# A change to a kernel

A Trainium2 kernel in raw Bass. Each change is traced through the code before it is run; then its result is given, and at the end why.

## The inputs

From the reference program:

~~~python
kernel_name = 'mk_xattn_ffn_d2_seqx_r8_2a8dde'
~~~

The reference program's inputs, by name, type and shape:

~~~text
x: float32 [2, 512, 128]
ctx_1024: float32 [2, 154, 128]
mask_BxS2_bk0: bool [2, 154]
L0_xattn_Wq: float32 [128, 128]
L0_xattn_bq: float32 [128]
L0_xattn_Wk: float32 [128, 128]
L0_xattn_bk: float32 [128]
L0_xattn_Wv: float32 [128, 128]
L0_xattn_bv: float32 [128]
L0_xattn_Wo: float32 [128, 128]
L0_xattn_bo: float32 [128]
L0_xattn_gamma: float32 [128]
L0_xattn_beta: float32 [128]
L0_ffn_wf: float32 [128, 128]
L0_ffn_uf: float32 [128, 128]
L0_ffn_bf: float32 [128]
L0_ffn_wi: float32 [128, 128]
L0_ffn_ui: float32 [128, 128]
L0_ffn_bi: float32 [128]
L0_ffn_wc: float32 [128, 128]
L0_ffn_uc: float32 [128, 128]
L0_ffn_bc: float32 [128]
L0_ffn_wo: float32 [128, 128]
L0_ffn_uo: float32 [128, 128]
L0_ffn_bo: float32 [128]
L0_ffn_in_c: float32 [128]
L1_xattn_Wq: float32 [128, 128]
L1_xattn_bq: float32 [128]
L1_xattn_Wkv: float32 [128, 256]
L1_xattn_bkv: float32 [256]
L1_xattn_Wo: float32 [128, 128]
L1_xattn_bo: float32 [128]
L1_ffn_Wg: float32 [128, 8]
L1_ffn_bg: float32 [8]
L1_ffn_W1: float32 [8, 128, 256]
L1_ffn_b1: float32 [8, 256]
L1_ffn_W2: float32 [8, 256, 128]
L1_ffn_b2: float32 [8, 128]
~~~

## The kernel

This version passes the check below. Parts that the changes do not touch are left out, as marked.

~~~python
from contextlib import ExitStack
import concourse.bass as bass
from concourse import mybir
P = 128
NB = 2
NJ = 4
T = NJ * P
TK = 154
KB = 32
TKP = P + KB
KR = TK - P
H = 16
HD = P // H
HG = 4
HQ = H // HG
GW = 32
# ... lines 17 to 23 left out
QK_SCALE = float(HD) ** -0.5
SLOTS = ((0, 0), (0, 1), (1, 0), (1, 1), (0, 2), (2, 0))
ROW_MASK = len(SLOTS) * HD
# ... lines 27 to 41 left out
R_BK0, R_BV0, R_BV1 = R_BG + E, R_BG + E + P, R_BG + E + 2 * P
N_ROWS = R_BV1 + P
LN_X, LN_R, LN_X1, LN_X2, LN_X3 = range(5)
N_LN = 5
NJ_DVE = 2
T_NORM0, T_NORM1, T_NORM2, T_NORM3, T_TURN, T_PROJ, T_IN, T_GATE, T_PICK, T_COMB = range(10)
UNIT_PE = {1: (0, T_NORM0), 3: (0, T_NORM1), 4: (0, T_NORM2), 5: (0, T_NORM3), 7: (0, T_TURN), 9: (0, T_PROJ),
           11: (1, T_NORM0), 13: (0, T_IN), 15: (0, T_GATE), 18: (1, T_NORM1), 19: (0, T_COMB), 21: (1, T_NORM2)}
UNIT_ACT = {8: (0, T_PROJ), 13: (0, T_IN), 15: (0, T_GATE), 20: (0, T_COMB)}
UNIT_DVE = {1: (0, T_NORM0), 3: (0, T_NORM1), 4: (0, T_NORM2), 5: (0, T_NORM3), 9: (0, T_PROJ), 11: (1, T_NORM0),
            12: (0, T_IN), 15: (0, T_GATE), 16: (0, T_PICK), 18: (1, T_NORM1), 21: (1, T_NORM2)}
TAIL_PE = {1: T_TURN, 2: T_PROJ, 4: T_IN, 5: T_GATE, 7: T_COMB}
TAIL_ACT = {1: T_PROJ, 4: T_IN, 5: T_GATE, 7: T_COMB}
# ... lines 55 to 61 stand in the diff
        def sb(name, shape, dt=F32):
            return ctx.enter_context(nc.sbuf_tensor(name, shape, dt))
        bank = [ctx.enter_context(nc.psum_tensor(f"bank{i}", [P, 512], F32)) for i in range(8)]
        def sem(name):
            return ctx.enter_context(nc.semaphore(name))
        x_t = sb("x_t", [P, NB, NJ, P])
        ctx_t = sb("ctx_t", [P, NB, TKP])
        ctx_rep = sb("ctx_rep", [P, NB, HG, KB])
        mask_u = sb("mask_u", [1, NB, TKP], U8)
        mask_b = sb("mask_b", [1, NB, TKP], BF16)
        wc_s = sb("wc_s", [P, 4 * P])
        w0_s = sb("w0_s", [P, 2 * P])
        wf_s = sb("wf_s", [P, 8 * P])
# ... lines 75 to 89 left out
        ones_b = sb("ones_b", [3, T], BF16)
# ... lines 91 to 111 left out
        k0_e = sb("k0_e", [P, NB, 2, P])
        v0 = sb("v0", [P, NB, 2, P + 1])
        kv0 = sb("kv0", [P, NB, P + 1])
        a_n = sb("a_n", [P, NB, NJ, P])
        y_t = sb("y_t", [P, NB, NJ, P])
        x_beta = sb("x_beta", [P, NB, NJ, P])
        a_f = sb("a_f", [P, NB, T])
        q_m = sb("q_m", [P, NB, T])
        q_e = sb("q_e", [P, NB, T])
        q0 = sb("q0", [P, NB, T])
        den = q_e
        rden = q_m
        r_t = sb("r_t", [P, NB, NJ, P])
# ... lines 125 to 131 stand in the diff
        cell = y_t[:].rearrange("p b j d -> p b (j d)")
        uo_half = sb("uo_half", [P, P])
        h_f = cell
        x2 = x_t
        x2_bo = x_beta
        s_n = a_n
        s_f = a_f
        q1 = q_m
        q_r1 = q_e
        hid_h = sb("hid_h", [P, NB * 3, T], F32R)
        hid_l = sb("hid_l", [P, NB * 3, T], F32R)
        q_part = g_act[:, 0].bitcast(BF16).rearrange("p s (b t) -> p b s t", b=NB)
        q_stack = sb("q_stack", [P, H, T], BF16)
        k1 = g_act[:, 0, 1, 0:NB * TKP].rearrange("p (b k) -> p b k", b=NB)
        k_r1 = g_act[:, 0, 2, 0:NB * TKP].rearrange("p (b k) -> p b k", b=NB)
# ... lines 147 to 164 stand in the diff
        x3 = r_t
        e_n = z_n
        e_f = z_f
        e_h = sb("e_h", [P, NB, T], F32R)
        e_l = sb("e_l", [P, NB, T], F32R)
        logit = sb("logit", [P, NB, NJ, E])
        top_v = sb("top_v", [P, NB, NJ, E])
        top_i = sb("top_i", [P, NB, NJ, E], U32)
        top_f = sb("top_f", [P, NB, NJ, E])
        gap = sb("gap", [P, NB, NJ])
        gap_e = sb("gap_e", [P, NB, NJ])
        gap_1 = sb("gap_1", [P, NB, NJ])
        w_top = sb("w_top", [P, NB, 2, NJ])
        hit1 = sb("hit1", [P, NB, NJ, E])
        hit2 = sb("hit2", [P, NB, NJ, E])
        hit1w = sb("hit1w", [P, NB, NJ, E])
        hit2w = sb("hit2w", [P, NB, NJ, E])
        comb = sb("comb", [P, NB, NJ, E])
        comb_r = sb("comb_r", [P, NB, NJ, E])
        comb_part = sb("comb_part", [P, NB, NJ, 3, E], BF16)
# ... lines 185 to 191 stand in the diff
        ld_x = [sem(f"ld_x{b}") for b in range(NB)]
        ld_ctx = sem("ld_ctx")
        ld_row = sem("ld_row")
        ld_col = sem("ld_col")
        ld_mask = sem("ld_mask")
        ld_b2 = sem("ld_b2")
        ld_w0 = sem("ld_w0")
        ld_wf = sem("ld_wf")
        ld_w3 = sem("ld_w3")
        ld_w1 = sem("ld_w1")
        ld_w2 = sem("ld_w2")
        pool_step = sem("pool_step")
        consts_ready = sem("consts_ready")
        dve_step = sem("dve_step")
        eps_ready = sem("eps_ready")
        ones_ready = sem("ones_ready")
        bq0_ready = sem("bq0_ready")
        v_pad = sem("v_pad")
        v_ready = sem("v_ready")
        k1_ready = sem("k1_ready")
        den_ready = sem("den_ready")
        rden_ready = sem("rden_ready")
        b2_ready = sem("b2_ready")
        pad_ready = sem("pad_ready")
        mask_ready = sem("mask_ready")
        ctx_rep_ready = sem("ctx_rep_ready")
        var_ready = sem("var_ready")
        mean_ready = sem("mean_ready")
        rstd_ready = sem("rstd_ready")
        mean_rstd_ready = sem("mean_rstd_ready")
        ctx_a_mm = sem("ctx_a_mm")
        ctx_b_mm = sem("ctx_b_mm")
        k1_mm = sem("k1_mm")
# ... lines 225 to 228 left out
        v1_ready = sem("v1_ready")
# ... lines 230 to 260 left out
        s_ready = sem("s_ready")
        s_ready_act = sem("s_ready_act")
        s_tr = sem("s_tr")
        s_f_ready = sem("s_f_ready")
        q1_mm = sem("q1_mm")
        q_parts = sem("q_parts")
        q_stacked = [sem(f"q_stacked{b}") for b in range(NB)]
        score_mm = sem("score_mm")
        max_taken = sem("max_taken")
        nm_parts = sem("nm_parts")
        nm_tr = sem("nm_tr")
        nm_f_ready = sem("nm_f_ready")
# ... lines 273 to 286 stand in the diff
        o_f_ready = sem("o_f_ready")
        att1_mm = sem("att1_mm")
        x2_bo_ready = sem("x2_bo_ready")
        x3_ready = sem("x3_ready")
        w_hi = sem("w_hi")
        w_lo = sem("w_lo")
        e_ready = sem("e_ready")
        e_tr = sem("e_tr")
        e_f_ready = sem("e_f_ready")
        e_h_ready = sem("e_h_ready")
        e_l_ready = sem("e_l_ready")
        logit_mm = sem("logit_mm")
# ... lines 299 to 317 left out
        UPB = H + HQ
        UNITS = [(hq, i) for hq in range(HQ) for i in range(HG + 1)]
        UNITS_ALL = NB * UPB
# ... lines 321 to 328 left out
        ITEMS = []
        for n in range(END[0][0], len(GROUPS)):
            ITEMS.append(n)
            for b in range(NB):
                for k in range(2):
                    if n + 1 == END[b][k] + 3:
                        ITEMS.append((b, k))
        ITEMS.append((1, 1))
        ALONE = 7
        PER_UNIT = {u: 1 + (u % 2 if u < UPB else 0) for u in range(UNITS_ALL)}
        def items_after(u):
            lo = ALONE + sum(PER_UNIT[v] for v in range(u)) if u >= 0 else 0
# ... lines 341 to 365 stand in the diff
            for b in range(NB):
                sp.dma_start(x_t[:, b], x[b].rearrange("(p j) d -> p j d", j=NJ)).then_inc(ld_x[b], 16)
            sp.dma_start(row[:], rows.partition_broadcast(P)).then_inc(ld_row, 16)
            sp.dma_start(w0_s[:], w_l0).then_inc(ld_w0, 16)
            sp.dma_start(wf_s[:], w_ffn).then_inc(ld_wf, 16)
            sp.dma_start(w3_s[:], w_l1).then_inc(ld_w3, 16)
            for p in range(3):
                sp.dma_start(b2_s[p * E:(p + 1) * E], b2).then_inc(ld_b2, 16)
            sp.dma_start(w1_s[:], w1.rearrange("e d h -> d e h")).then_inc(ld_w1, 16)
            sp.wait_ge(mask_ready, 1)
            for b in range(NB):
                sp.dma_start(q_stack[BP * b + ROW_MASK:BP * b + ROW_MASK + 1],
                             ones_b[0:1, :].rearrange("p (o t) -> p o t", o=1).broadcast_to([1, H, T]))\
                  .then_inc(q_stacked[b], 16)
                sp.dma_start(k_stack[BP * b + ROW_MAX:BP * b + ROW_MAX + 3],
                             ones_b[:, 0:TKP].rearrange("p (o t) -> p o t", o=1).broadcast_to([3, H, TKP]))\
                  .then_inc(k_stacked[b], 16)
            sp.wait_ge(k_parts, 1)
            for b in range(NB):
                for s, (_, kp) in enumerate(SLOTS):
                    sp.dma_start(k_stack[BP * b + HD * s:BP * b + HD * s + HD], k_part[:, b, kp])\
                      .then_inc(k_stacked[b], 16)
                sp.dma_start(k_stack[BP * b + ROW_MASK:BP * b + ROW_MASK + 1],
                             mask_b[0:1, b:b + 1, :].broadcast_to([1, H, TKP])).then_inc(k_stacked[b], 16)
            for b in range(NB):
                for part in range(3):
                    sp.wait_ge(q_parts, 3 * b + part + 1)
                    for s, (qp, _) in enumerate(SLOTS):
                        if qp == part:
                            sp.dma_start(q_stack[BP * b + HD * s:BP * b + HD * s + HD], q_part[:, b, qp])\
# ... lines 396 to 406 left out
        def _(pool):
            steps = [0]
            def link(ins):
                steps[0] += 1
                ins.then_inc(pool_step, 1)
                pool.wait_ge(pool_step, steps[0])
# ... lines 413 to 427 left out
            def weight_lo(k):
# ... lines 429 to 431 left out
                pool.tensor_tensor(lo[:, s], w[:, s], h[:, s].bitcast(F32), ALU.subtract).then_inc(w_lo, 1)
            def add_rows(dst, src, off, b, done):
                v = row[:, off:off + P].rearrange("p (o d) -> p o d", o=1).broadcast_to([P, NJ, P])
                pool.tensor_tensor(dst[:, b], src[:, b], v, ALU.add).then_inc(done, 1)
# ... lines 436 to 439 left out
                pool.wait_ge(ld_x[b], 16)
                add_rows(x_beta, x_t, R_BETA, b, x_beta_ready)
            pool.wait_ge(k1_ready, 1)
            link(pool.tensor_copy(k_part[:, :, 0], k1[:]))
            link(pool.tensor_tensor(k_r1[:], k1[:], k_part[:, :, 0], ALU.subtract))
            link(pool.tensor_copy(k_part[:, :, 1], k_r1[:]))
            pool.tensor_tensor(k_part[:, :, 2], k_r1[:], k_part[:, :, 1], ALU.subtract).then_inc(k_parts, 1)
            for b in range(NB):
                rstd_of(LN_R, b)
            for b in range(NB):
                rstd_of(LN_X1, b)
            pool.wait_ge(v_pad, 1)
# ... lines 452 to 470 stand in the diff
            pool.wait_ge(w_lo, 4)
            pool.dma_start(w2_s[:], w2.rearrange("e (c p) d -> p e c d", p=P)).then_inc(ld_w2, 16)
            for b in range(NB):
                rstd_of(LN_X2, b)
            for b in range(NB):
                add_rows(x2_bo, x2, R_BO1, b, x2_bo_ready)
            def rows_of(k):
                return ident[0:3 * E, k * E:(k + 1) * E].rearrange("p (e o) -> p e o", o=1)\
                    .broadcast_to([3 * E, E, P])
            link(pool.tensor_tensor(pick_e[:], rows_of(0), rows_of(1), ALU.add))
            link(pool.tensor_tensor(pick_e[:], pick_e[:], rows_of(2), ALU.add))
            pool.wait_ge(ld_b2, 48)
            link(pool.tensor_copy(b2_part[:, 0], b2_s[:]))
            link(pool.tensor_tensor(b2_r[:], b2_s[:], b2_part[:, 0], ALU.subtract))
            link(pool.tensor_copy(b2_part[:, 1], b2_r[:]))
            pool.tensor_tensor(b2_part[:, 2], b2_r[:], b2_part[:, 1], ALU.subtract).then_inc(b2_ready, 1)
            for k in range(4, 8):
                weight_lo(k)
            def hidden_lo(b, e):
                for c in range(HC):
                    if not lo_on_pool(b * E + e, c):
                        continue
                    g = (b * E + e) * HC + c
                    pool.wait_ge(hid_hi[c], b * E + e + 1)
                    if g >= NH:
                        pool.wait_ge(y_mm, (g - NH) // HC + 1)
                    pool.tensor_tensor(hid_l[:, g % NH], hid[:, g % NH], hid_h[:, g % NH].bitcast(F32),
                                       ALU.subtract).then_inc(hid_lo_pool, 1)
# ... lines 499 to 515 stand in the diff
                hidden_lo(0, e)
            for e in range(E):
                hidden_lo(1, e)
        @block.scalar
        def _(act):
            act.dma_start(ctx_t[:, :, 0:TK], ctxt).then_inc(ld_ctx, 16)
            act.dma_start(wc_s[:], w_ctx).then_inc(ld_ctx, 16)
            act.dma_start(col[:], cols).then_inc(ld_col, 16)
            act.dma_start(mask_u[:, :, 0:TK], mask).then_inc(ld_mask, 16)
            def copy_out(src, dst, ready, n, done):
                act.wait_ge(ready, n)
                nc.scalar.activation(dst, src, ACT.Copy).then_inc(done, 1)
            def weight_hi(k):
# ... lines 529 to 531 left out
                nc.scalar.activation(h[:, s], w[:, s], ACT.Copy).then_inc(w_hi, 1)
            def values_out(b):
                act.wait_ge(v0_ready, b + 1)
                nc.scalar.activation(v1[:, b, 0], bank[b][:, 2 * P:3 * P], ACT.Copy)
                nc.scalar.activation(v1[:, b, 1], bank[2 + b][:, 2 * P:3 * P], ACT.Copy).then_inc(v1_ready, 1)
# ... lines 537 to 542 left out
            def key_exp(b):
                act.wait_ge(k0_neg, b + 1)
                nc.scalar.activation(k0_e[:, b], k0_m[:, b], ACT.Exp).then_inc(k0_exp, 1)
# ... lines 546 to 578 left out
            nc.scalar.activation(uo_half[:], wf_s[:, 7 * P:8 * P], ACT.Copy, scale=0.5).then_inc(uo_ready, 1)
# ... lines 580 to 588 left out
            for step in range(NB):
                bias = gate0 if step == 0 else gate1
                for g in range(3):
# ... lines 592 to 594 left out
                    nc.scalar.activation(g_act[:, step, g], bank[3 * step + g][:], ACT.Tanh,
# ... lines 596 to 598 left out
                nc.scalar.activation(h_f[:, b], bank[b][:], ACT.Tanh, bias=col[:, C_BOF:C_BOF + 1],
                                     scale=1.0).then_inc(h_act, 1)
            for b in range(NB):
                normalise(LN_X2, b, lambda b, j: x2[:, b, j], s_n, s_ready_act)
                copy_out(bank[2 + b][:], s_f[:, b], s_tr, b + 1, s_f_ready)
            for k in range(4, 8):
                weight_hi(k)
            def max_out(b, k):
                n = 3 * HALVES[k][1]
                if b == 1:
                    act.wait_ge(nm_stacked[0][k], 16)
                src = bank[TB[ITEMS.index((b, k)) % 2]]
                copy_out(src[0:n, 0:T // 2].bitcast(BF16), nm_f[k][:], nm_tr, 2 * b + k + 1, nm_f_ready)
# ... lines 612 to 631 stand in the diff
                if piece == T_PROJ:
                    copy_out(first, o_f[:, b], o_tr, b + 1, o_f_ready)
                elif piece == T_IN:
                    copy_out(first, e_h[:, b], e_tr, b + 1, e_h_ready)
                    nc.scalar.activation(e_f[:, b], first, ACT.Copy).then_inc(e_f_ready, 1)
                elif piece == T_GATE:
                    act.wait_ge(gap_ready, b + 1)
                    nc.scalar.activation(gap_e[:, b], gap[:, b], ACT.Exp).then_inc(gap_exp, 1)
                elif piece == T_COMB:
                    copy_out(bank[TB[0]][0:3 * E, 0:T // 2].bitcast(BF16), comb_f[:, b], comb_tr, b + 1,
                             comb_f_ready)
            def spread_comb(n):
# ... lines 644 to 647 left out
                nc.scalar.activation(comb_b[:, n % NCB], bank[XP[b][1]][:], ACT.Copy).then_inc(comb_b_ready, 1)
            def hidden(n):
                b, e = divmod(n, E)
                for c in range(HC):
                    g = n * HC + c
                    act.wait_ge(h1_mm, g + 1)
                    if g >= NH:
                        act.wait_ge(y_mm, (g - NH) // HC + 1)
                        n_pool, n_dve = lo_counts(g - NH + 1)
                        act.wait_ge(hid_lo_pool, n_pool)
                        if n_dve:
                            act.wait_ge(hid_lo_dve, n_dve)
                    v = e * HC + c
                    nc.scalar.activation(hid[:, g % NH], bank[RING[g % 4]][:], ACT.Relu,
                                         bias=col[:, C_B1 + v:C_B1 + v + 1], scale=1.0).then_inc(hid_full, 1)
            def hidden_hi(n):
                g = n * HC + 1
                act.wait_ge(weighted, g + 1)
                nc.scalar.activation(hid_h[:, g % NH], hid[:, g % NH], ACT.Copy).then_inc(hid_hi[1], 1)
            act.wait_ge(q_stacked[1], 16 * (len(SLOTS) + 1))
# ... lines 668 to 675 stand in the diff
                            max_out(*ITEMS[i])
                if u == UNITS_ALL + 2:
                    hidden(0)
                m, late = divmod(u - LAG - 1, HG + 1)
                if late == HG and m >= 0:
                    group_out(m)
                if u - UPB in UNIT_ACT:
                    tail(*UNIT_ACT[u - UPB])
            for n in range(NB * E + 1):
                if n < NB * E:
                    spread_comb(n)
                    if n > 0:
# ... lines 688 to 700 left out
        def _(pe):
# ... lines 702 to 806 left out
            def max_turn(b, k):
                pe.wait_ge(nm_parts, 2 * b + k + 1)
                nm_ps = bank[TB[ITEMS.index((b, k)) % 2]][0:3 * HALVES[k][1], 0:T // 2].bitcast(BF16)
# ... lines 810 to 827 left out
            def st(u):
                b, n = divmod(u, UPB)
                hq, i = UNITS[n]
                pe.wait_ge(nm_stacked[b][0], 16)
                if hq * HG + (i if i < HG else HG - 1) >= HALVES[1][0]:
# ... lines 833 to 835 left out
                else:
                    pe.wait_ge(prob_ready, u - 3)
                o = bank[RING[u % 4]]
                if i < HG:
                    last = pe.matmul(o[:], k_stack[BP * b:BP * b + ROWS_ALL, hq * HG + i, 0:P],
                                     q_stack[BP * b:BP * b + ROWS_ALL, hq * HG + i], start=True, stop=True)
                else:
                    for g in range(HG):
                        last = pe.matmul(o[KB * g:KB * g + KB], k_stack[BP * b:BP * b + ROWS_ALL, hq * HG + g, P:TKP],
                                         q_stack[BP * b:BP * b + ROWS_ALL, hq * HG + g], start=True, stop=True)
                last.then_inc(st_mm, 1)
            def pv(u):
                b, n = divmod(u, UPB)
# ... lines 849 to 869 stand in the diff
                if piece <= T_NORM3:
                    hq = piece - T_NORM0
                    pe.wait_ge(o_ev_ready, b * HQ + hq + 1)
                    if b == 1 and hq < 3:
                        pe.wait_ge((o_f_ready, gap_ready, comb_f_ready)[hq], 1)
                    if b == 0 and hq == 0:
                        pe.wait_ge(max_taken, len(GROUPS))
# ... lines 877 to 883 stand in the diff
                    last.then_inc(o_turned, 1)
                elif piece == T_TURN:
                    pe.wait_ge(o_ready, b + 1)
                    transposes(first, o_t[:, b], o_tr)
                elif piece == T_PROJ:
                    pe.wait_ge(o_f_ready, b + 1)
                    for j in range(NJ):
                        last = pe.matmul(second[:, j * P:(j + 1) * P], o_f[:, b, j * P:(j + 1) * P],
                                         w3_s[:, P:2 * P], start=True, stop=True)
# ... lines 893 to 899 stand in the diff
                    for j in range(NJ):
                        last = pe.matmul(second[:, j * E:(j + 1) * E], e_f[:, b, j * P:(j + 1) * P],
                                         w3_s[:, 2 * P:2 * P + E], start=True, stop=True)
                    last.then_inc(logit_mm, 1)
                elif piece == T_COMB:
                    pe.wait_ge(comb_ready, b + 1)
                    pe.wait_ge(e_l_ready, b + 1)
                    comb_ps = first[0:3 * E, 0:T // 2].bitcast(BF16)
                    for j in range(NJ):
                        last = pe.transpose(comb_ps[:, j * P:(j + 1) * P], comb_part[:, b, j], ident_b[:])
                    last.then_inc(comb_tr, 1)
            def comb_spread(n):
                b, e = divmod(n, E)
                if e == 0:
                    pe.wait_ge(comb_f_ready, b + 1)
                    pe.wait_ge(o_ev_ready, NB * HQ)
# ... lines 916 to 919 left out
            def up(n):
# ... lines 921 to 923 left out
                for c in range(HC):
                    g = n * HC + c
                    if g == 0:
                        pe.wait_ge(prob_ready, UNITS_ALL)
# ... lines 928 to 935 left out
            def down(n):
# ... lines 937 to 942 left out
                for c in range(HC):
                    g = n * HC + c
                    pe.wait_ge(hid_hi[c], n + 1)
                    n_pool, n_dve = lo_counts(g + 1)
                    pe.wait_ge(hid_lo_pool, n_pool)
                    if n_dve:
                        pe.wait_ge(hid_lo_dve, n_dve)
                    hh, hl = hid_h[:, g % NH], hid_l[:, g % NH]
# ... lines 951 to 967 left out
            for u in range(-1, UNITS_ALL + LAG):
                if 0 <= u < UNITS_ALL:
                    st(u)
                if u == UNITS_ALL + 2:
# ... lines 972 to 974 left out
                if u < UNITS_ALL:
                    for i in items_after(u):
                        item(i)
                if u - UPB in UNIT_PE:
                    tail(*UNIT_PE[u - UPB])
# ... lines 980 to 997 left out
        def _(dve):
            steps = [0]
            def link(ins):
                steps[0] += 1
                ins.then_inc(dve_step, 1)
                dve.wait_ge(dve_step, steps[0])
            def ln_stats(n, b, src):
# ... lines 1005 to 1010 left out
                dve.tensor_scalar(vare[:, n, b], mv[:, n, b, :, 1], EPS_LN, None, ALU.add).then_inc(var_ready, 1)
                dve.tensor_scalar(neg_mean[:, n, b], mv[:, n, b, :, 0], -1.0, None, ALU.mult).then_inc(mean_ready, 1)
            def ln_apply(n, b, src, dst, tiles=NJ):
                dve.wait_ge(rstd_ready, n * NB + b + 1)
                for j in range(tiles):
                    last = dve.scalar_tensor_tensor(out=dst[:, b, j], in0=src[:, b, j], scalar=mv[:, n, b, j, 0:1],
                                                    in1=rstd[:, n, b, j:j + 1].broadcast_to([P, P]),
                                                    op0=ALU.subtract, op1=ALU.mult)
                return last
            def by_tile(ap):
                return ap.rearrange("p (j d) -> p j d", j=NJ)
            dve.memset(ctx_t[:, :, TK:TKP], 0.0).then_inc(pad_ready, 1)
            dve.memset(eps_den[:], EPS_DEN).then_inc(eps_ready, 1)
# ... lines 1024 to 1030 stand in the diff
            for g in range(HG):
                last = dve.tensor_copy(ctx_rep[:, :, g], ctx_t[:, :, P:TKP])
            last.then_inc(ctx_rep_ready, 1)
            dve.wait_ge(ld_x[1], 16)
            ln_stats(LN_X, 1, x_t[:, 1])
# ... lines 1036 to 1045 stand in the diff
               .then_inc(mask_ready, 1)
            dve.wait_ge(ld_row, 16)
            def keys_values(b):
                dve.wait_ge(ctx_a_mm, b + 1)
                dve.tensor_tensor(k0_b[:, b, 0], bank[b][:, 0:P], row[:, R_BK0:R_BK0 + P], ALU.add)
                dve.wait_ge(ctx_b_mm, b + 1)
                link(dve.tensor_tensor(k0_b[:, b, 1], bank[2 + b][:, 0:P], row[:, R_BK0:R_BK0 + P], ALU.add))
                dve.tensor_scalar(k0_m[:, b], k0_b[:, b], 0.0, None, ALU.min).then_inc(k0_neg, 1)
                dve.tensor_tensor(v0[:, b, 0, 0:P], bank[b][:, P:2 * P], row[:, R_BV0:R_BV0 + P], ALU.add)
                dve.tensor_tensor(v0[:, b, 1, 0:P], bank[2 + b][:, P:2 * P], row[:, R_BV0:R_BV0 + P],
                                  ALU.add).then_inc(v0_ready, 1)
            def keys_phi(b):
                dve.wait_ge(k0_exp, b + 1)
                dve.scalar_tensor_tensor(out=k0[:, b], in0=k0_b[:, b], scalar=1.0, in1=k0_e[:, b],
                                         op0=ALU.add, op1=ALU.max).then_inc(k0_ready, 1)
# ... lines 1061 to 1063 left out
            def queries_phi(b):
                dve.wait_ge(q0_exp, b + 1)
                dve.scalar_tensor_tensor(out=q0[:, b], in0=bank[6 + b][:], scalar=bq0_1[:], in1=q_e[:, b],
                                         op0=ALU.add, op1=ALU.max).then_inc(q0_ready, 1)
# ... lines 1068 to 1089 left out
            dve.tensor_tensor(gate0[:, 2:3], bank[1][:, 2:3], col[:, C_BC:C_BC + 1], ALU.add)
            dve.tensor_scalar(gate0[:, 0:1], bank[1][:, 0:1], col[:, C_BF:C_BF + 1], 0.5, ALU.add, ALU.mult)
            dve.tensor_scalar(gate0[:, 1:2], bank[1][:, 1:2], col[:, C_BI:C_BI + 1], 0.5, ALU.add, ALU.mult)
# ... lines 1093 to 1099 left out
            for j in range(NJ):
                last = dve.scalar_tensor_tensor(out=r_t[:, 0, j], in0=bank[4][:, j * P:(j + 1) * P],
                                                scalar=mv[:, LN_R, 0, j, 0:1], in1=gamma[:, j],
                                                op0=ALU.subtract, op1=ALU.mult)
# ... lines 1104 to 1106 left out
            for j in range(NJ):
                last = dve.scalar_tensor_tensor(out=x1[:, 0, j], in0=r_t[:, 0, j],
                                                scalar=rstd[:, LN_R, 0, j:j + 1], in1=x_beta[:, 0, j],
                                                op0=ALU.mult, op1=ALU.add)
# ... lines 1111 to 1113 left out
            link(dve.tensor_tensor(r_t[:, 1], y_t[:, 1], gamma, ALU.mult))
            dve.wait_ge(x_beta_ready, 2)
            link(dve.tensor_tensor(x1[:, 1], r_t[:, 1], x_beta[:, 1], ALU.add))
# ... lines 1117 to 1119 left out
            for step in range(NB):
                dve.wait_ge(gates_act, 3 * step + 1)
                if step == 0:
                    dve.tensor_scalar(g_f[:, 0], g_act[:, 0, 0], 1.0, c0_half[:], ALU.add, ALU.mult)
                else:
                    dve.scalar_tensor_tensor(out=g_f[:, 1], in0=g_act[:, 1, 0], scalar=1.0, in1=cell[:, 0],
                                             op0=ALU.add, op1=ALU.mult)
                dve.wait_ge(gates_act, 3 * step + 3)
                link(dve.scalar_tensor_tensor(out=g_i[:, step], in0=g_act[:, step, 1], scalar=1.0,
                                              in1=g_act[:, step, 2], op0=ALU.add, op1=ALU.mult))
                dve.scalar_tensor_tensor(out=cell[:, step], in0=g_i[:, step], scalar=0.5 if step == 0 else 1.0,
                                         in1=g_f[:, step], op0=ALU.mult, op1=ALU.add).then_inc(cell_ready, 1)
                dve.wait_ge(cell_ready, step + 1)
            for b in range(NB):
                dve.wait_ge(h_tr, b + 1)
                dve.tensor_tensor(x2[:, b], by_tile(bank[6 + b][:]), x1[:, b], ALU.add).then_inc(x2_ready, 1)
# ... lines 1136 to 1139 left out
            for b in range(NB):
                dve.wait_ge(q1_mm, b + 1)
                link(dve.tensor_scalar(q1[:, b], bank[4 + b][:], col[:, C_BQ1:C_BQ1 + 1], QK_SCALE, ALU.add,
                                       ALU.mult))
                dve.tensor_copy(q_part[:, b, 0], q1[:, b]).then_inc(q_parts, 1)
                dve.wait_ge(q_parts, 3 * b + 1)
                link(dve.tensor_tensor(q_r1[:, b], q1[:, b], q_part[:, b, 0], ALU.subtract))
                dve.tensor_copy(q_part[:, b, 1], q_r1[:, b]).then_inc(q_parts, 1)
                dve.wait_ge(q_parts, 3 * b + 2)
                dve.tensor_tensor(q_part[:, b, 2], q_r1[:, b], q_part[:, b, 1], ALU.subtract).then_inc(q_parts, 1)
            def maximum(n):
                b, k, j, h0, nh = GROUPS[n]
                dve.wait_ge(score_mm, n + 1)
                src = bank[bank_of(n)][:, 0:nh * TK]
                dve.tensor_reduce(nmax[:, b, j, h0:h0 + nh], src.rearrange("p (h k) -> p h k", k=TK),
                                  AX.X, ALU.max, negate=True).then_inc(max_taken, 1)
                if n + 1 == END[b][k]:
                    h0, nh = HALVES[k]
                    whole, rest, part = nmax[:, b, :, h0:h0 + nh], nm_r1[:, b, :, h0:h0 + nh], nm_part[k][:, b]
                    dve.wait_ge(max_taken, n + 1)
                    link(dve.tensor_copy(part[:, :, 0], whole))
# ... lines 1161 to 1197 stand in the diff
                        dve.wait_ge(o_normed, (b + 1) * HQ)
                        dve.memset(o_done[:], 0.0).then_inc(o_ready, 1)
                elif piece == T_PROJ:
                    dve.wait_ge(att1_mm, b + 1)
                    dve.wait_ge(x2_bo_ready, b + 1)
                    dve.tensor_tensor(x3[:, b], by_tile(second[:]), x2_bo[:, b], ALU.add).then_inc(x3_ready, 1)
                    dve.wait_ge(x3_ready, b + 1)
                    ln_stats(LN_X3, b, x3[:, b])
                elif piece == T_IN:
                    ln_apply(LN_X3, b, x3, e_n).then_inc(e_ready, 1)
                elif piece == T_GATE:
                    dve.wait_ge(e_f_ready, b + 1)
                    dve.tensor_tensor(e_l[:, b], first[:], e_h[:, b].bitcast(F32), ALU.subtract)\
# ... lines 1211 to 1213 left out
                    link(dve.tensor_tensor(logit[:, b], second[:, 0:NJ * E].rearrange("p (j e) -> p j e", j=NJ),
                                           bg, ALU.add))
# ... lines 1216 to 1218 left out
                    dve.tensor_tensor(gap[:, b], top_v[:, b, :, 1], top_v[:, b, :, 0], ALU.subtract)\
# ... lines 1220 to 1224 left out
                elif piece == T_PICK:
# ... lines 1226 to 1234 left out
                    link(dve.tensor_scalar(gap_1[:, b], gap_e[:, b], 1.0, None, ALU.add))
# ... lines 1236 to 1239 left out
                    link(dve.tensor_tensor(comb[:, b], hit1w[:, b], hit2w[:, b], ALU.add))
                    link(dve.tensor_copy(comb_part[:, b, :, 0], comb[:, b]))
                    link(dve.tensor_tensor(comb_r[:, b], comb[:, b], comb_part[:, b, :, 0], ALU.subtract))
                    link(dve.tensor_copy(comb_part[:, b, :, 1], comb_r[:, b]))
                    dve.tensor_tensor(comb_part[:, b, :, 2], comb_r[:, b], comb_part[:, b, :, 1],
                                      ALU.subtract).then_inc(comb_ready, 1)
            def hidden(n):
                for c in range(HC):
                    g = n * HC + c
                    h = hid[:, g % NH]
# ... lines 1250 to 1252 left out
                    if c == 0:
                        dve.wait_ge(weighted, g + 1)
                        dve.tensor_copy(hid_h[:, g % NH], h).then_inc(hid_hi[0], 1)
            def hidden_lo(n):
                for c in range(HC):
                    if not lo_on_pool(n, c):
                        g = n * HC + c
                        dve.wait_ge(hid_hi[c], n + 1)
                        dve.tensor_tensor(hid_l[:, g % NH], hid[:, g % NH], hid_h[:, g % NH].bitcast(F32),
                                          ALU.subtract).then_inc(hid_lo_dve, 1)
            def finish(k):
                b, tiles, to = OUT[k]
                dve.wait_ge(y_tr, k + 1)
                dve.tensor_tensor(res[:, b, tiles], by_tile(bank[to][:])[:, tiles], x3[:, b, tiles], ALU.add)\
                   .then_inc(res_ready, 1)
            dve.tensor_copy(iota_f[:], iota_u[:])
# ... lines 1269 to 1278 stand in the diff
                            maximum(ITEMS[i])
                if u - UPB in UNIT_DVE:
                    tail(*UNIT_DVE[u - UPB])
            tail(1, T_NORM3)
            for n in range(NB * E + 1):
                if n < NB * E:
                    hidden(n)
                if n >= 1:
                    hidden_lo(n - 1)
                if n in TAIL_DVE:
                    tail(1, TAIL_DVE[n])
                if n == E + 3:
# ... lines 1291 to 1293 left out
def kernel(**inputs):
# ... lines 1295 to 1298 left out
    def by_feature(m):
        return m.reshape(m.shape[:-1] + (H, HD)).swapaxes(-1, -2).reshape(m.shape)
# ... lines 1301 to 1303 left out
    laid = {
# ... lines 1305 to 1307 left out
        "w_ctx": np.concatenate([a["L0_xattn_Wk"].T, a["L0_xattn_Wv"].T, wv1, by_feature(wk1)], axis=1),
        "w_l0": np.concatenate([a["L0_xattn_Wq"].T, a["L0_xattn_Wo"].T], axis=1),
        "w_ffn": np.concatenate([a["L0_ffn_" + n].T for n in W_FFN], axis=1),
# ... lines 1311 to 1325 left out
    args.append(nc.dram_tensor("out_x", (NB, T, P), F32, kind="ExternalOutput").ap())
# ... lines 1327 to 1329 left out
~~~

## The check

Each version is built for the chip and then run in the instruction-level simulator with its race detector on. The run must end, and the outputs must be finite and agree with the reference within bounds. A version can fail by a data race, a semaphore race, a deadlock, NaN or inf, wrong values, a read of memory that it has not written, or a refusal by the build. The simulator fills memory that was never written with NaN and refuses most reads of bytes that still belong to an earlier tile.

## Change 1, to the kernel above

~~~diff
--- before.py
+++ after.py
@@ -55,7 +55,6 @@
 TAIL_DVE = {1: T_PROJ, 2: T_IN, 4: T_GATE, 5: T_PICK}
 TAIL_LN = 2
 LN_X3_UNIT = 10
-SPLIT = (("AP", "--", "AP", "AP", "--"), ("AP", "--", "AP", "--", "AP"))
 LAG = 4
 def two_blocks(nc, x, ctxt, mask, w_ctx, w_l0, w_ffn, w_l1, cols, rows, w1, w2, b2, out):
     with ExitStack() as ctx:
@@ -125,7 +124,9 @@
         x1 = sb("x1", [P, NB, NJ, P])
         z_n = a_n
         z_f = q0
-        g_act = sb("g_act", [P, NB, 3, T])
+        NPR = 2 * (HG + 1)
+        prob = sb("prob", [P, NPR, T])
+        g_act = prob[:, 0:NB * 3].rearrange("p (b g) t -> p b g t", b=NB)
         g_f = q_m
         g_i = q_e
         u_f = g_act[:, :, 0]
@@ -147,18 +148,13 @@
         k_part = g_act[:, 1, 1].bitcast(BF16)[:, 0:NB * 3 * TKP].rearrange("p (b s k) -> p b s k", b=NB, s=3)
         k_stack = sb("k_stack", [P, H, TKP], BF16)
         v1 = k0_m
-        v1f = k0_e
-        v_a = sb("v_a", [P, NB, HQ, HG, HG * GW], F32R)
-        v_b = sb("v_b", [P, NB, HQ, HG * GW], F32R)
+        v_a = sb("v_a", [P, NB, H, GW])
+        v_b = sb("v_b", [P, NB, HQ, HG * GW])
         nmax = sb("nmax", [P, NB, NJ, H])
         nm_r1 = sb("nm_r1", [P, NB, NJ, H])
         nm_part = [sb(f"nm_part{k}", [P, NB, NJ, 3, n], BF16) for k, (_, n) in enumerate(HALVES)]
         nm_f = [sb(f"nm_f{k}", [3 * n, T], BF16) for k, (_, n) in enumerate(HALVES)]
-        NPR = NB * 3
-        prob = g_act[:].rearrange("p s g t -> p (s g) t")
-        prob_h, prob_l = hid_h, hid_l
         o_ev = ((q_m[:, 0], q_m[:, 1], q_e[:, 0], q_e[:, 1]), (a_f[:, 0], a_f[:, 1], cell[:, 0], cell[:, 1]))
-        o_sum = r_t[:].rearrange("p b j d -> p b (j d)").rearrange("p b (q n d) -> p b q n d", q=HQ, d=HD)
         rsum = sb("rsum", [P, NB, HQ, NJ * HG])
         o_t = z_n
         o_f = z_f
@@ -185,7 +181,7 @@
         comb_f = k0[0:3 * E].rearrange("p b c d -> p (b c d)").bitcast(BF16).rearrange("p (b t) -> p b t", b=NB)
         NCB = 3
         comb_b = w1_s[:].rearrange("p e h -> p (e h)")[:, 0:NCB * T].rearrange("p (n t) -> p n t", t=T)
-        NH = NPR
+        NH = NB * 3
         hid = prob
         y_f = q_m
         res = x1
@@ -273,14 +269,9 @@
         nm_stacked = [[sem(f"nm_stacked{b}_{k}") for k in range(2)] for b in range(NB)]
         st_mm = sem("st_mm")
         prob_ready = sem("prob_ready")
-        prob_hi_act = sem("prob_hi_act")
-        prob_hi_dve = sem("prob_hi_dve")
-        prob_lo_pool = sem("prob_lo_pool")
-        prob_lo_dve = sem("prob_lo_dve")
         pv_mm = sem("pv_mm")
         o_ev_ready = sem("o_ev_ready")
         o_normed = sem("o_normed")
-        o_summed = sem("o_summed")
         o_turned = sem("o_turned")
         o_ready = sem("o_ready")
         o_tr = sem("o_tr")
@@ -341,25 +332,13 @@
             return range(lo, min(len(ITEMS), lo + (PER_UNIT[u] if u >= 0 else ALONE)))
         def bank_of(n):
             return RING[n % 4] if n < END[0][0] else TB[ITEMS.index(n) % 2]
-        def hi_by(u):
-            return SPLIT[u // UPB][u % UPB % (HG + 1)][0]
-        def lo_by(u):
-            return SPLIT[u // UPB][u % UPB % (HG + 1)][1]
-        def hi_counts(n):
-            at = [hi_by(u) for u in range(n)]
-            return at.count("A"), at.count("D")
-        def p_lo_counts(n):
-            at = [lo_by(u) for u in range(n)]
-            return at.count("P"), at.count("D")
+        def pv_done(u):
+            return u // (HG + 1) * 2 + (2 if u % (HG + 1) == HG else 1)
         def lo_on_pool(n, c):
             return n != NB * E - 1 and (c == 0 or n % 2 == 0 or n < E)
         def lo_counts(n):
             at = [lo_on_pool(v // HC, v % HC) for v in range(n)]
             return sum(at), n - sum(at)
-        def wait_both(engine, sem_a, sem_b, counts):
-            for s_, n in zip((sem_a, sem_b), counts):
-                if n:
-                    engine.wait_ge(s_, n)
         block = ctx.enter_context(nc.Block())
         @block.sync
         def _(sp):
@@ -452,19 +431,14 @@
             for b in range(NB):
                 pool.wait_ge(v1_ready, b + 1)
                 bv = row[:, R_BV1:R_BV1 + P].rearrange("p (o d) -> p o d", o=1).broadcast_to([P, 2, P])
-                link(pool.tensor_tensor(v1f[:, b], v1[:, b], bv, ALU.add))
+                link(pool.tensor_tensor(v_a[:, b, :, 0:HD], v1[:, b, 0].rearrange("p (h d) -> p h d", d=HD),
+                                        bv[:, 0].rearrange("p (h d) -> p h d", d=HD), ALU.add))
                 for g in range(HG):
-                    whole = v1f[:, b, 0].rearrange("p (q g d) -> p q g d", g=HG, d=HD)[:, :, g]
-                    hi = v_a[:, b, :, g, GW * g:GW * g + HD]
-                    link(pool.tensor_copy(hi, whole))
-                    link(pool.tensor_tensor(v_a[:, b, :, g, GW * g + HD + 1:GW * g + 2 * HD + 1], whole,
-                                            hi.bitcast(F32), ALU.subtract))
                     q = slice(KB * g, KB * g + KB)
-                    whole = v1f[q, b, 1].rearrange("p (q g d) -> p q g d", g=HG, d=HD)[:, :, g]
-                    hi = v_b[q, b, :, GW * g:GW * g + HD]
-                    link(pool.tensor_copy(hi, whole))
-                    link(pool.tensor_tensor(v_b[q, b, :, GW * g + HD + 1:GW * g + 2 * HD + 1], whole,
-                                            hi.bitcast(F32), ALU.subtract))
+                    whole = v1[q, b, 1].rearrange("p (q g d) -> p q g d", g=HG, d=HD)[:, :, g]
+                    link(pool.tensor_tensor(v_b[q, b, :, GW * g:GW * g + HD], whole,
+                                            bv[q, 1].rearrange("p (q g d) -> p q g d", g=HG, d=HD)[:, :, g],
+                                            ALU.add))
             pool.memset(v_done[:], 0.0).then_inc(v_ready, 1)
             for k in range(0, 4):
                 weight_lo(k)
@@ -499,17 +473,6 @@
             for u in range(UNITS_ALL):
                 if u == UPB + LN_X3_UNIT:
                     rstd_of(LN_X3, 0)
-                if lo_by(u) != "P":
-                    continue
-                n_act, n_dve = hi_counts(u + 1)
-                if hi_by(u) == "A":
-                    pool.wait_ge(prob_hi_act, n_act)
-                else:
-                    pool.wait_ge(prob_hi_dve, n_dve)
-                if u >= NPR:
-                    pool.wait_ge(pv_mm, u - NPR + 1)
-                pool.tensor_tensor(prob_l[:, u % NPR], prob[:, u % NPR], prob_h[:, u % NPR].bitcast(F32),
-                                   ALU.subtract).then_inc(prob_lo_pool, 1)
             for e in range(E):
                 if e == TAIL_LN:
                     rstd_of(LN_X3, 1)
@@ -612,20 +575,11 @@
             def exps(u):
                 act.wait_ge(st_mm, u + 1)
                 if u >= NPR:
-                    if hi_by(u - NPR) == "-":
-                        act.wait_ge(pv_mm, u - NPR + 1)
-                    else:
-                        wait_both(act, prob_lo_pool, prob_lo_dve, p_lo_counts(u - NPR + 1))
+                    act.wait_ge(pv_mm, pv_done(u - NPR))
                 nc.scalar.activation(prob[:, u % NPR], bank[RING[u % 4]][:], ACT.Exp).then_inc(prob_ready, 1)
-            def prob_hi(u):
-                if hi_by(u) == "A":
-                    act.wait_ge(prob_ready, u + 1)
-                    if u >= NPR:
-                        act.wait_ge(pv_mm, u - NPR + 1)
-                    nc.scalar.activation(prob_h[:, u % NPR], prob[:, u % NPR], ACT.Copy).then_inc(prob_hi_act, 1)
             def group_out(m):
                 b, hq = divmod(m, HQ)
-                act.wait_ge(pv_mm, b * UPB + (hq + 1) * (HG + 1))
+                act.wait_ge(pv_mm, pv_done(b * UPB + hq * (HG + 1) + HG))
                 nc.scalar.activation(o_ev[b][hq], bank[PV[m % 2]][:], ACT.Copy).then_inc(o_ev_ready, 1)
             def tail(b, piece):
                 first = bank[TB[0]][:]
@@ -668,8 +622,6 @@
             for u in range(-1, UNITS_ALL + LAG + 1):
                 if 0 <= u < UNITS_ALL:
                     exps(u)
-                if 0 <= u - 1 < UNITS_ALL:
-                    prob_hi(u - 1)
                 if u < UNITS_ALL:
                     for i in items_after(u):
                         if isinstance(ITEMS[i], tuple):
@@ -849,21 +801,20 @@
                 hq, i = UNITS[n]
                 m = b * HQ + hq
                 o = bank[PV[m % 2]]
-                if u == 0:
-                    pe.wait_ge(v_ready, 1)
-                    pe.wait_ge(q_parts, 3 * NB)
-                if i == 0 and m >= 2:
-                    pe.wait_ge(o_ev_ready, m - 1)
-                values = v_a[:, b, hq, i] if i < HG else v_b[:, b, hq]
-                if hi_by(u) == "-":
-                    pe.wait_ge(prob_ready, u + 1)
-                    last = pe.matmul(o[:], values.bitcast(F32), prob[:, u % NPR], start=i == 0, stop=i == HG)
+                if i < HG - 1:
+                    return
+                pe.wait_ge(prob_ready, u + 1)
+                if i == HG - 1:
+                    if m == 0:
+                        pe.wait_ge(v_ready, 1)
+                        pe.wait_ge(q_parts, 3 * NB)
+                    if m >= 2:
+                        pe.wait_ge(o_ev_ready, m - 1)
+                    for g in range(HG):
+                        last = pe.matmul(o[GW * g:GW * g + GW], v_a[:, b, hq * HG + g], prob[:, (u - i + g) % NPR],
+                                         start=True, stop=False)
                 else:
-                    wait_both(pe, prob_hi_act, prob_hi_dve, hi_counts(u + 1))
-                    wait_both(pe, prob_lo_pool, prob_lo_dve, p_lo_counts(u + 1))
-                    for part in (prob_h, prob_l):
-                        last = pe.matmul(o[:], values, part[:, u % NPR],
-                                         start=i == 0 and part is prob_h, stop=i == HG and part is prob_l)
+                    last = pe.matmul(o[:], v_b[:, b, hq], prob[:, u % NPR], start=False, stop=True)
                 last.then_inc(pv_mm, 1)
             def tail(b, piece):
                 first, second = (bank[i] for i in TB)
@@ -877,7 +828,7 @@
                     if b == 0 and hq == 1:
                         pe.wait_ge(nm_f_ready, 2 * NB)
                     if hq >= 2:
-                        pe.wait_ge(o_summed, b * HQ + hq - 1)
+                        pe.wait_ge(o_normed, b * HQ + hq - 1)
                     for j in range(NJ):
                         last = pe.transpose(bank[TB[hq % 2]][:, j * P:(j + 1) * P],
                                             o_ev[b][hq][:, j * P:(j + 1) * P], ident[:])
@@ -893,7 +844,7 @@
                     last.then_inc(att1_mm, 1)
                 elif piece == T_IN:
                     pe.wait_ge(e_ready, b + 1)
-                    pe.wait_ge(o_summed, HQ + 1)
+                    pe.wait_ge(o_normed, HQ + 1)
                     transposes(first, e_n[:, b], e_tr)
                 elif piece == T_GATE:
                     pe.wait_ge(e_f_ready, b + 1)
@@ -1024,7 +975,7 @@
             dve.memset(v0[:, :, :, P:P + 1], 1.0)
             dve.memset(ones_b[:], 1.0)
             link(dve.memset(mask_b[:], MASKED))
-            link(dve.memset(v_a[:].bitcast(F32), 0.0))
+            link(dve.memset(v_a[:], 0.0))
             dve.wait_ge(ld_x[0], 16)
             ln_stats(LN_X, 0, x_t[:, 0])
             dve.wait_ge(ld_ctx, 32)
@@ -1036,10 +987,10 @@
             dve.wait_ge(ld_col, 16)
             dve.tensor_scalar(bq0_1[:], col[:, C_BQ0:C_BQ0 + 1], 1.0, None, ALU.add)
             dve.tensor_scalar(bq0_neg[:], col[:, C_BQ0:C_BQ0 + 1], -1.0, None, ALU.mult).then_inc(bq0_ready, 1)
-            link(dve.memset(v_b[:].bitcast(F32), 0.0))
+            link(dve.memset(v_b[:], 0.0))
+            dve.memset(v_a[:, :, :, HD:HD + 1], 1.0)
             for g in range(HG):
-                dve.memset(v_a[:, :, :, g, GW * g + HD:GW * g + HD + 1].bitcast(F32), 1.0)
-                last = dve.memset(v_b[KB * g:KB * g + KB, :, :, GW * g + HD:GW * g + HD + 1].bitcast(F32), 1.0)
+                last = dve.memset(v_b[KB * g:KB * g + KB, :, :, GW * g + HD:GW * g + HD + 1], 1.0)
             last.then_inc(v_pad, 1)
             dve.wait_ge(ld_mask, 16)
             dve.tensor_scalar(mask_b[:, :, 0:TK], mask_u[:, :, 0:TK], MASKED, None, ALU.mult)\
@@ -1161,37 +1112,16 @@
                     link(dve.tensor_tensor(rest, whole, part[:, :, 0], ALU.subtract))
                     link(dve.tensor_copy(part[:, :, 1], rest))
                     dve.tensor_tensor(part[:, :, 2], rest, part[:, :, 1], ALU.subtract).then_inc(nm_parts, 1)
-            def prob_hi(u):
-                if hi_by(u) == "D":
-                    dve.wait_ge(prob_ready, u + 1)
-                    if u >= NPR:
-                        dve.wait_ge(pv_mm, u - NPR + 1)
-                    dve.tensor_copy(prob_h[:, u % NPR], prob[:, u % NPR]).then_inc(prob_hi_dve, 1)
-            def prob_lo(u):
-                if lo_by(u) == "D":
-                    n_act, n_dve = hi_counts(u + 1)
-                    if hi_by(u) == "A":
-                        dve.wait_ge(prob_hi_act, n_act)
-                    else:
-                        dve.wait_ge(prob_hi_dve, n_dve)
-                    if u >= NPR:
-                        dve.wait_ge(pv_mm, u - NPR + 1)
-                    dve.tensor_tensor(prob_l[:, u % NPR], prob[:, u % NPR], prob_h[:, u % NPR].bitcast(F32),
-                                      ALU.subtract).then_inc(prob_lo_dve, 1)
             def tail(b, piece):
                 first, second = (bank[i] for i in TB)
                 if piece <= T_NORM3:
                     hq = piece - T_NORM0
                     dve.wait_ge(o_turned, b * HQ + hq + 1)
                     view = bank[TB[hq % 2]][:].rearrange("p (n c) -> p n c", c=GW)
-                    dve.tensor_copy(o_sum[:, b, hq], view[:, :, HD + 1:2 * HD + 1])
                     link(dve.reciprocal(rsum[:, b, hq], view[:, :, HD]))
-                    dve.tensor_tensor(o_sum[:, b, hq], view[:, :, 0:HD], o_sum[:, b, hq], ALU.add)\
-                       .then_inc(o_summed, 1)
-                    dve.wait_ge(o_summed, b * HQ + hq + 1)
                     f = slice(hq * HG * HD, (hq + 1) * HG * HD)
                     dve.tensor_tensor(o_t[:, b, :, f].rearrange("p j (g d) -> p j g d", d=HD),
-                                      o_sum[:, b, hq].rearrange("p (j g) d -> p j g d", j=NJ),
+                                      view[:, :, 0:HD].rearrange("p (j g) d -> p j g d", j=NJ),
                                       rsum[:, b, hq].rearrange("p (j g o) -> p j g o", j=NJ, o=1)
                                       .broadcast_to([P, NJ, HG, HD]), ALU.mult).then_inc(o_normed, 1)
                     if piece == T_NORM3:
@@ -1269,10 +1199,6 @@
             for n in range(END[0][0]):
                 maximum(n)
             for u in range(-1, UNITS_ALL + LAG):
-                if 0 <= u < UNITS_ALL:
-                    prob_hi(u)
-                if 1 <= u <= UNITS_ALL:
-                    prob_lo(u - 1)
                 if u < UNITS_ALL:
                     for i in items_after(u):
                         if not isinstance(ITEMS[i], tuple):
~~~

### Trace

1. The diff, hunk by hunk.
 - `SPLIT` is removed.
 - `prob` becomes its own tensor `[P, NPR, T]` with `NPR = 10`. `g_act` becomes a view of its slots 0..5.
 - `v_a` becomes `[P, NB, H, GW]` and `v_b` plain F32. `v1f`, `prob_h`, `prob_l` and `o_sum` go, and `NH = NB * 3`.
 - Semaphores `prob_hi_*`, `prob_lo_*` and `o_summed` are removed, and `pv_done` replaces the count helpers.
 - Pool: V bias is added straight into `v_a`/`v_b`, and the lo subtractions leave the unit loop.
 - ACT: `exps` and `group_out` wait through `pv_done`, and `prob_hi` goes.
 - PE: `pv` issues four 32-column matmuls at i=3 and one 128-column matmul at i=4. `tail` waits `o_normed`.
 - DVE: new memsets, no prob work, and normalisation straight from PSUM.

2. Space. `prob` takes 10*2048 = 20480 B against the old `g_act` 12288, so +8192. `v_a` goes from 2*4*4*128*4 = 16384 to 2*16*32*4 = 4096, so -12288. `v_b` is unchanged at 4096. The net is -4096 B per partition, so space cannot be a new refusal.

3. View names. `g_act[:, step, g]` lands at slot 3*step+g, the old order. `q_part`, `k1`, `k_r1`, `k_part` and `u_f` therefore overlay the same six slots relative to each other. `NPR`, `prob` and `NB` exist before the view is formed. `exps(0)` overwrote this region before as well: its `st_mm` wait follows PE waits, and ACT has `act.wait_ge(q_stacked[1], 16 * (len(SLOTS) + 1))`. Slots 6..9 are fresh and first written by `exps(6..9)`.

4. Who fills `v_a`? DVE: `link(dve.memset(v_a[:], 0.0))`, later `dve.memset(v_a[:, :, :, HD:HD + 1], 1.0)`, and then the four `v_b` one-columns with `last.then_inc(v_pad, 1)`. Pool waits `v_pad` and then writes 0:8. Columns 9..31 stay zero. The v_a ones memset and the first v_b one-columns carry no increment, but they are ahead of `last` on the Vector queue, which the Trainium skill's PSUM page calls strict FIFO. Their bytes are also disjoint from Pool's 0:HD. PE reads them after `v_ready`, which is downstream of `v_pad`. Zero fills are linked before the ones. All bytes are written.

5. Pool shapes. The `v_a[:, b, :, 0:HD]` output is [128,16,8]; the input `v1[:, b, 0]` splits to [128,16,8], and `bv[:, 0]` likewise. For `v_b`, the output is [32,4,8] and `whole` is `(q g d)` at g, [32,4,8]; bias matches on the same partitions. Head hq*4+g is the index PE uses. Every add is under `link`, and `v_done` follows before `v_ready`. `v1` was already read here after `v1_ready`. All operands are in SBUF, which Pool requires.

6. `pv` by hand. Units 0,1,2 return. Unit 3 waits `prob_ready >= 4`, `v_ready` and `q_parts >= 6`, and reads `prob[(3-3+g)%10]` = slots 0..3; `pv_mm`=1. Unit 4 reads slot 4 through `v_b`; `pv_mm`=2. A middle trip: unit 23 (b=1, hq=0) reads slots 0..3, pv_mm=9; unit 24 makes 10. Last: unit 38 reads slots 5..8, pv_mm=15; unit 39 reads slot 9, pv_mm=16. `pv_done(3)=1`, `pv_done(4)=2`, `pv_done(24)=10`, `pv_done(39)=16`. The counts agree.

7. Slot reuse. `exps(10)` waits `pv_done(0)=1`, whose matmul block read slots 0..3. `exps(13)` waits 1 and `exps(14)` waits `pv_done(4)=2`. The increment sits on the last of four matmuls, and the skill's TensorE page says matmuls complete in program order. Every overwrite follows its reader.

8. Can this lock up? With `LAG`=4, unit v's `pv` presumably falls in PE trip v+4 (the call is left out). `exps(u)` needs at most unit u-7, so trip u-3. Besides its `nm_stacked` waits, which the diff does not touch, `st(u)` needs `prob_ready` u-3 from u = 4 on. Group m's start needs `o_ev_ready` m-1, from ACT trip 5(m-2)+9 = 5m-1, while PE is at 5m+7. `group_out(m)` at ACT trip 5m+9 needs unit 5m+4, PE trip 5m+8. No cycle.

9. Does accumulation survive split columns? Four `start=True, stop=False` matmuls write partitions 32g..32g+31, one quadrant each. Per the skill's PSUM page, clearing is per bank and written quadrant, so none erases another. The full-width `start=False` matmul finds all bits set and adds. `v_b` is nonzero only on partitions 32g.. for columns 32g.., matching how `st` packs tail keys. Output start partitions 0/32/64/96 are legal column tiles, as in `o[KB * g:KB * g + KB]`. N=512 fits one bank, and both operands are F32. The check's view of four opened groups closed by one wider matmul is not printed.

10. PV bank evacuation. Group m with m>=2 waits `o_ev_ready` m-1 before its start. Group 0's wait on `q_parts` moved to unit 3, still ahead of the first PV write in this function. All 128 partitions are written before `group_out` reads.

11. Tail banks. DVE now reads PSUM in the final multiply, so the bank is released by `o_normed`. PE hq=2, b=0 waits 1; hq=3 waits 2. For b=1, hq=2 waits 5 and hq=3 waits 6. `T_IN` for b=0 at UNIT_PE 13 waits `HQ + 1`=5, produced by DVE's (1, T_NORM0) at 11. `T_TURN` waits `o_ready`, issued after `o_normed >= 4`. Each index names the last reader of that bank.

12. The normalising instruction. `reciprocal` is linked, then `view[:, :, 0:HD]` as [128,4,4,8] times `rsum` broadcast to the same shape, into `o_t` with the same shape. There is one PSUM input, and the output is in SBUF. The old lo columns no longer exist, so no term is lost.

13. Is `hid` over `prob` safe with ten slots? Slots 0..5 last hold units 30..35. `hidden(0)` on ACT trip 42 writes slots 0,1. `group_out(6)` on trip 39 waited `pv_done(34)`=14, covering units 30..34. `group_out(7)` on trip 44 waits 16 before any later `hidden`, so slot 5 is free too. `hid_h` and `hid_l` have no prob readers left.

14. Removed waits. DVE and Pool lose `prob_ready`/`pv_mm` waits that guarded only the deleted copies. DVE touches `hid` through `hidden`, whose first waits are left out, and through `hidden_lo`, which waits `hid_hi`; the visible `weighted` and `hid_hi` order its consumers. `o_ev[0]` overwrites `q_m`/`q_e`: ACT waits `pv_mm`, and PE had waited `q_parts` 6. An unseen wait on the old `pv_mm` total would hang; no printed line has one.

15. Weighing. Slots, counts, banks and shapes all close. The riskiest new access is the four quadrant starts into one PV bank followed by the wide accumulate; it is closed by per-quadrant clearing and `start=False, stop=True` on the same queue. A pass is expected, with some risk from builder rules on fp32 column tiles and from left-out lines.

Verdict before the run: it passes the check (chance of passing: 84 in 100).

### Result

The version passed the check. It also gave the right result on a Trainium2 chip.

## Why change 1 passed

A near version failed with a data race:

~~~text
RaceCondition: Serialization hazard (Pool instruction with Q7 core 2 reading SBUF partitions 32-47 then Pool instruction with Q7 core 0 reading SBUF partitions 32-47): the earlier instruction is Pool instruction #29 and engine Pool is only synchronized with Pool instructions through #27 when the current instruction issues; two Q7 cores both reading, or both writing, the same 16 SBUF partitions at the same time can corrupt data and hang the Pool engine (seen on trn2 hardware). Make the Pool engine wait for the earlier instruction's completion before it issues the current one.
Earlier instruction:
[cut]
~~~

From that version to this one:

~~~diff
--- before.py
+++ after.py
@@ -204,5 +204,4 @@
         bq0_ready = sem("bq0_ready")
         v_pad = sem("v_pad")
-        v_added = sem("v_added")
         v_ready = sem("v_ready")
         k1_ready = sem("k1_ready")
@@ -433,13 +432,12 @@
                 pool.wait_ge(v1_ready, b + 1)
                 bv = row[:, R_BV1:R_BV1 + P].rearrange("p (o d) -> p o d", o=1).broadcast_to([P, 2, P])
-                pool.tensor_tensor(v_a[:, b, :, 0:HD], v1[:, b, 0].rearrange("p (h d) -> p h d", d=HD),
-                                   bv[:, 0].rearrange("p (h d) -> p h d", d=HD), ALU.add).then_inc(v_added, 1)
+                link(pool.tensor_tensor(v_a[:, b, :, 0:HD], v1[:, b, 0].rearrange("p (h d) -> p h d", d=HD),
+                                        bv[:, 0].rearrange("p (h d) -> p h d", d=HD), ALU.add))
                 for g in range(HG):
                     q = slice(KB * g, KB * g + KB)
                     whole = v1[q, b, 1].rearrange("p (q g d) -> p q g d", g=HG, d=HD)[:, :, g]
-                    pool.tensor_tensor(v_b[q, b, :, GW * g:GW * g + HD], whole,
-                                       bv[q, 1].rearrange("p (q g d) -> p q g d", g=HG, d=HD)[:, :, g],
-                                       ALU.add).then_inc(v_added, 1)
-            pool.wait_ge(v_added, NB * (HG + 1))
+                    link(pool.tensor_tensor(v_b[q, b, :, GW * g:GW * g + HD], whole,
+                                            bv[q, 1].rearrange("p (q g d) -> p q g d", g=HG, d=HD)[:, :, g],
+                                            ALU.add))
             pool.memset(v_done[:], 0.0).then_inc(v_ready, 1)
             for k in range(0, 4):
~~~

The easiest place to break was the Pool block that builds `v_a` and `v_b`. The `v_a` add covers 128 partitions from start 0, so Q7 core 2 reads partitions 32-47. The `v_b` add for g = 1 takes `q = slice(KB * g, KB * g + KB)`, start 32, and cores are counted from the operand's start, so core 0 reads the same 32-47. The g = 0 add between them starts at 0 and keeps the same cores on its partitions.

The near version issued these adds with only `.then_inc(v_added, 1)` and waited once, at the end, for `NB * (HG + 1)` = 10. That protects the reader of the finished values, not one add from the next. The message fits: core 2 then core 0 on partitions 32-47, earlier instruction #29, Pool synchronized only through #27. The pair is likely the `v_a` add and the g = 1 `v_b` add of one `b`.

In this version both adds stand inside `link(...)`, whose `pool.wait_ge(pool_step, steps[0])` holds Pool until each completes. The rule, that two cores may not both read or both write the same 16 partitions at once, comes from the message. The Trainium skill's GPSIMD page adds that consecutive Pool instructions are no barrier between cores.

The trace in hindsight. The forecast was right. One sentence of step 11 is too broad: for b=1, hq=2 the `o_normed` index 5 does not name the last reader of `TB[0]`, because `T_IN` and `T_COMB` of b=0 use that bank after (1, T_NORM0); the last reader there is ACT's copy into `comb_f`, which PE's `comb_f_ready` wait covers. Step 5 carries the deciding line, "Every add is under `link`", but does not say why it is needed: it never sets the start-0 add beside the start-32 add, so the Q7 core hazard goes unnamed, and step 15 puts the main risk in the PV bank instead. The pass settles for the build and simulator the doubt in step 9 about four quadrant starts closed by one wide `start=False` matmul; the chip run separately gave the right result. It also shows that the left-out lines bring no fault that the check finds, though it does not print them: the placement of `pv` presumed in step 8, and the unseen `pv_mm` wait and `hidden` waits in step 14. The recounted values hold: 16 for `pv_done(39)`, slots 5..8 for unit 38, and -4096 B net.

To carry over. When a change puts full-width Pool instructions next to ones starting at partition 32 or higher, count the Q7 cores from each operand's start and check that a completion wait stands between any two that put different cores on the same 16 partitions, even if they only read shared data or write disjoint bytes.
